# A change to a kernel

A Trainium2 kernel in raw Bass. Each change is traced through the code before it is run; then its result is given, and at the end why.

## The inputs

The reference program's inputs, by name, type and shape:

~~~text
x: float32 [4096, 512]
adj: float32 [4096, 4096]
L0_gnn_W: float32 [512, 512]
L0_gnn_b: float32 [512]
L0_gnn_src_proj: float32 [1, 8, 64]
L0_gnn_trg_proj: float32 [1, 8, 64]
L1_gnn_Wks: float32 [8, 512, 64]
L1_gnn_Wqs: float32 [8, 512, 64]
L1_gnn_Wvs: float32 [8, 512, 64]
L1_gnn_Wo: float32 [8, 64, 512]
~~~

## The kernel

This version passes the check below. Parts that the changes do not touch are left out, as marked.

~~~python
import math
from contextlib import ExitStack
import concourse.bass as bass
from concourse import mybir
F32 = mybir.dt.float32
F16 = mybir.dt.float16
BF16 = mybir.dt.bfloat16
ALU = mybir.AluOpType
ACT = mybir.ActivationFunctionType
AX = mybir.AxisListType
P = 128
N = 4096
F = 512
H = 8
D = 64
HP = H // 2
NT = N // P
KC = F // P
QB = 512
NB = N // QB
SUB = QB // P
# ... lines 22 to 24 left out
DEN = 32
QUAD = P // DEN
QK_SCALE = 256.0
W_SCALE = 256.0
H_SCALE = 16.0
TERMS = ((0, 0), (0, 1), (1, 0))
# ... lines 31 to 36 stand in the diff
def layer0_project(nc, T, DR):
    with ExitStack() as ctx:
        def sb(name, shape, dt=F32):
            return ctx.enter_context(nc.sbuf_tensor(name, shape, dt))
        def pb(name, shape, dt=F32):
            return ctx.enter_context(nc.psum_tensor(name, shape, dt))
        def sem(name):
            return ctx.enter_context(nc.semaphore("a_" + name))
        rows = [sb(f"a_rows{s}", [P, N]) for s in range(SUB)]
        xg = sb("a_xg", [P, SUB, F])
# ... lines 47 to 55 left out
        bias = sb("a_bias", [P, F])
# ... lines 57 to 64 left out
        r_sb = sb("a_r", [H, QB])
# ... lines 66 to 71 stand in the diff
        small = pb("a_small", [P, 3, P])
        tq = small[:, 0, 0:SUB * 2 * H].rearrange("p (s k) -> p s k", s=SUB)
        setup, amp = small[:, 1, 0:KC * 2 * H], small[0:NT, 2, :]
        s_passed = sem("waits_passed")
# ... lines 76 to 91 left out
        s_set = sem("projected_weights")
# ... lines 93 to 96 left out
        s_wv = sem("wv")
# ... lines 98 to 101 left out
        s_vw = sem("v_weighted")
# ... lines 103 to 127 left out
        def in_blocks(eng, body):
            with eng.Fori(0, NB - 1) as g:
                body(g, False)
            body(NB - 1, True)
        @block.gpsimd
        def _(pool):
# ... lines 134 to 148 stand in the diff
        @block.vector
        def _(dve):
            dve.wait_ge(s_set, 1)
            nc.vector.tensor_copy(wpj[:, :, :], setup.rearrange("p (c k) -> p c k", c=KC)).then_inc(s_setc, 1)
            dve.wait_ge(s_set, 2)
# ... lines 154 to 176 left out
            def store_v(g, s):
                dve.wait_ge(s_vp, g * SUB + (s + 1))
                rows = T["V"][:, bass.ds(g * SUB + s, 1), :, :].rearrange("p a h k -> p (a h) k")
                nc.vector.scalar_tensor_tensor(out=rows[:, :, 0:D], in0=vp[s][:, :].rearrange("p (h k) -> p h k", h=H),
                                               scalar=1.0 / (W_SCALE * H_SCALE),
                                               in1=bias[:, :].rearrange("p (h k) -> p h k", h=H),
# ... lines 183 to 189 stand in the diff
                                               op0=ALU.mult, op1=ALU.add).then_inc(s_tc, 1)
# ... lines 191 to 218 left out
        def _(act):
            act.wait_ge(s_w, 16 * 7)
            nc.scalar.activation(wS[:, 0, :, :], wT[:, :, :], ACT.Copy, scale=W_SCALE).then_inc(s_wh, 1)
            act.wait_ge(s_setc, 2)
# ... lines 223 to 229 stand in the diff
            def relu(g):
                act.wait_ge(s_norm, g + 1)
                for s in range(SUB):
                    nc.scalar.activation(h[:, s, :], xg[:, s, :], ACT.Relu, bias=nmr[:, s:s + 1],
                                         scale=rstd[:, s:s + 1]).then_inc(s_h, 1)
            root(0)
            relu(0)
            def body(g, last):
# ... lines 238 to 241 left out
                nc.scalar.activation(st[:, :], stp[:, :], ACT.Identity, bias=bp[:, :],
                                     scale=1.0 / (W_SCALE * H_SCALE)).then_inc(s_st, 1)
                act.wait_ge(s_rout, g * 16 + 16)
                act.wait_ge(s_st, g + 1)
                nc.scalar.activation(r_sb[:, :], st[0:H, :], ACT.Exp, scale=0.99).then_inc(s_r, 1)
                act.wait_ge(s_r, g + 1)
# ... lines 248 to 254 stand in the diff
            in_blocks(act, body)
            act.wait_ge(s_rout, 16 * NB + 16)
        @block.tensor
        def _(pe):
# ... lines 259 to 272 left out
            def body(g, last):
# ... lines 274 to 287 left out
                for s in range(SUB):
# ... lines 289 to 294 left out
                    if s == 1:
                        wait_apart(pe, s_st, g + 1, s_passed)
                        for u in range(SUB):
                            mm = nc.tensor.transpose(tq[:, u, :], st[:, u * P:(u + 1) * P], T["identf"][0:2 * H, 0:2 * H])
                        mm.then_inc(s_tq, 1)
            in_blocks(pe, body)
# ... lines 301 to 323 stand in the diff
        def pb(name, shape, dt=F32):
            return ctx.enter_context(nc.psum_tensor(name, shape, dt))
        def sem(name):
            return ctx.enter_context(nc.semaphore("b_" + name))
        R = sb("b_R", [P, 2, H, QB])
        am = sb("b_am", [P, 2, QB])
# ... lines 330 to 344 stand in the diff
        s_sub = sem("adj_shifted")
        s_exp = sem("adj_exp")
        s_expS = sem("adj_exp_sbuf")
        s_nu = sem("u_negated")
        s_gap = sem("r_over_u")
        s_G = sem("max_of_r_and_u")
        s_P = sem("p_by_vector")
# ... lines 352 to 357 stand in the diff
        s_x = sem("x_in")
# ... lines 359 to 367 left out
        def _(sp):
            def load_r(nb, par):
                sp.dma_start(am[:, par, :], DR["amax"][bass.ds(nb * QB, QB)].partition_broadcast(P)).then_inc(s_am[par], 16)
                for h in range(H):
                    sp.dma_start(R[:, par, h, :], DR["r"][h, bass.ds(nb * QB, QB)].partition_broadcast(P)).then_inc(s_R[par], 16)
            def load_a(nb, k):
# ... lines 374 to 380 stand in the diff
            def body(nb, half, par, first, last):
                for k in range(LOADS):
                    if not (first and k < STAGES):
                        wait_apart(sp, s_exp, nb * NT + (PAIR * (k - STAGES) + PAIR), s_passed)
                        wait_apart(sp, s_expS, nb * NT + (PAIR * (k - STAGES) + PAIR), s_passed)
                    load_a(nb, k)
                    if k == STAGES and not last:
# ... lines 388 to 394 stand in the diff
                            store(nb - 1)
                        sp.dma_start(xg[:, :, :], DR["x"][bass.ds(nb * QB, QB), :].rearrange("(s p) f -> p s f", p=P)).then_inc(s_x, 16)
            each_block(sp, body)
# ... lines 398 to 404 stand in the diff
                if m % PAIR == 0:
                    k = m // PAIR
# ... lines 407 to 429 stand in the diff
                        for ahead in range(SHIFT_AHEAD):
# ... lines 431 to 472 stand in the diff
            each_block(act, body)
            for b in range(BANKS):
# ... lines 475 to 484 stand in the diff
                        dve.wait_ge(s_R[par], half * (16 * H) + 16 * H)
                    dve.wait_ge(s_exp, nb * NT + (m + 1))
                    if not (first and m < P_STEPS):
                        dve.wait_ge(s_used, nb * NT + (m - P_STEPS + 1))
                    for h in range(HV):
# ... lines 490 to 517 stand in the diff
    PAIRS = 2 * HP
    with ExitStack() as ctx:
        def sb(name, shape, dt=F32):
            return ctx.enter_context(nc.sbuf_tensor(name, shape, dt))
        def pb(name, shape, dt=F32):
            return ctx.enter_context(nc.psum_tensor(name, shape, dt))
        def sem(name):
            return ctx.enter_context(nc.semaphore("c_" + name))
        xg = sb("c_xg", [P, SUB, F])
# ... lines 527 to 529 left out
        WS = [sb(f"c_w{x}S", [P, 2, KC, F], F16) for x in "qkv"]
# ... lines 531 to 534 left out
        nmr = sb("c_nmr", [P, SUB])
# ... lines 536 to 542 stand in the diff
        s_passed = sem("waits_passed")
# ... lines 544 to 557 left out
        s_hi = sem("hi")
# ... lines 559 to 564 stand in the diff
        block = ctx.enter_context(nc.Block())
        @block.sync
        def _(sp):
# ... lines 568 to 572 left out
            with sp.Fori(0, NB) as g:
                for j in range(PAIRS):
                    sp.wait_ge(s_lo, g * PAIRS + (j + 1))
                    row, i, to = (j % HP) * P, j % RING, "qk"[j // HP]
                    for half, tile in (("h", hi), ("l", lo)):
                        sp.dma_start(DR[to + half][row:row + P, bass.ds(g * QB, QB)], tile[:, i, :]).then_inc(s_qout[i], 16)
# ... lines 579 to 585 stand in the diff
        def in_blocks(eng, body):
            with eng.Fori(0, NB - 1) as g:
                body(g, False)
            body(NB - 1, True)
# ... lines 590 to 595 stand in the diff
                    wait_apart(pool, s_h, g * SUB + (s + 1), s_passed)
                    pool.dma_start(xg[:, s, :], DR["x1"][bass.ds(g * QB + s * P, P), :]).then_inc(s_x[s], 16)
        @block.vector
        def _(dve):
# ... lines 600 to 620 left out
            def body(g, last):
# ... lines 622 to 625 left out
                for j in range(PAIRS):
# ... lines 627 to 631 left out
                    if not last and j == SUB:
                        aggregate(g + 1)
                    if not last and j == SUB + 1:
# ... lines 635 to 647 stand in the diff
            def relu(g, s):
                if s == 0:
                    act.wait_ge(s_norm, g + 1)
                nc.scalar.activation(h[:, s, :], xg[:, s, :], ACT.Relu, bias=nmr[:, s:s + 1],
                                     scale=rstd[:, s:s + 1]).then_inc(s_h, 1)
# ... lines 653 to 658 left out
            def body(g, last):
# ... lines 660 to 662 left out
                for j in range(PAIRS):
                    act.wait_ge(s_qout[j % RING], g * (32 * PAIRS // RING) + 32 * (j // RING + 1))
                    act.wait_ge(s_qp, g * PAIRS + (j + 1))
                    nc.scalar.activation(hi[:, j % RING, :], qp[j % 2][:, :], ACT.Copy, scale=UNSCALE).then_inc(s_hi, 1)
                    if not last and j == SUB:
                        root(g + 1)
# ... lines 669 to 675 stand in the diff
            in_blocks(act, body)
        @block.tensor
        def _(pe):
            pe.wait_ge(s_ws, 3)
            pe.sem_inc(s_hT, KC)
# ... lines 681 to 708 left out
def layer1_attention(nc, T, DR):
# ... lines 710 to 712 left out
    LAG = 2
    F_RING, H_RING = 4, 8
    H_STEPS = H_RING // 2
    GROUPS = 4
    PER = NT // GROUPS
# ... lines 718 to 720 left out
    CH = N // CW
    CHUNKS = SUB * CH
    M1_USES = HP + SUB
    ROW_OPS = 2 * CH + 3
# ... lines 725 to 731 stand in the diff
    MASK_FLOOR = -32768.0 / EXP_SCALE
    def guards_of(mb):
        def upto(step):
            return GUARDS * min(max(step - FIRST_G + 1, 0), LAST_G - FIRST_G + 1) // (LAST_G - FIRST_G + 1)
# ... lines 736 to 768 left out
    START.append(("crow", 1, uses_))
# ... lines 770 to 777 stand in the diff
    def by_pool(t):
# ... lines 779 to 781 left out
    with ExitStack() as ctx:
        def sb(name, shape, dt=F32):
            return ctx.enter_context(nc.sbuf_tensor(name, shape, dt))
        def pb(name, shape, dt=F32):
            return ctx.enter_context(nc.psum_tensor(name, shape, dt))
        def sem(name):
# ... lines 788 to 794 stand in the diff
        MT = sb("d_MT", [P, NT, QB], BF16)
# ... lines 796 to 799 left out
        PH = sb("d_PH", [P, H_RING, QB], F16)
        PL = sb("d_PL", [P, H_RING, QB], F16)
# ... lines 802 to 822 stand in the diff
        s_passed = sem("waits_passed")
        s_const = sem("const_in")
        s_set = sem("constants_set")
# ... lines 826 to 835 left out
        s_P = sem("exp_done")
# ... lines 837 to 839 left out
        s_G = sem("guard_scores")
        s_gm = sem("guard_max")
        s_cm = sem("row_max")
# ... lines 843 to 852 stand in the diff
        block = ctx.enter_context(nc.Block())
        def load_ka(sp, par, hp):
            for x in range(2):
                row = (2 * hp + x) * D
                sp.dma_start(KA[0:D, par, x, :], DR["kh"][row:row + D, :]).then_inc(s_KA[par][x], 16)
# ... lines 858 to 873 left out
        def load_diagonals(sp, nb):
            for s in range(SUB):
                rows = bass.ds(nb * QB + s * P, P)
                sp.dma_start(dblk[:, s, :], DR["adj"][rows, bass.ds(nb * QB + s * P, P)]).then_inc(s_dblk, 16)
        def load_chunk(sp, nb, ci):
            s, c = divmod(ci, CH)
            sp.dma_start(stage[:, ci % 2, :], DR["adj"][bass.ds(nb * QB + s * P, P), c * CW:(c + 1) * CW]).then_inc(s_stage[ci % 2], 16)
        def chunk_done(ci):
# ... lines 882 to 888 stand in the diff
            for ci in range(2):
# ... lines 890 to 949 left out
        def _(pool):
            pool.sem_inc(s_lowp, PER_RING[1])
            with pool.Fori(0, NB) as nb:
                for t in range(TILES):
                    if by_pool(t):
# ... lines 955 to 962 stand in the diff
                act.wait_ge(s_crow, count)
                nc.scalar.activation(QL[D:P, par, x, :], misc0[D:P, :], ACT.Identity, bias=shift[D:P, :]).then_inc(s_m0, 1)
            def copy_mask(count, m):
                act.wait_ge(s_mtp, count)
# ... lines 967 to 973 stand in the diff
                if what == "mask":
                    copy_mask(k + 1, k)
            def body(nb, first):
                for hp in range(HP):
# ... lines 978 to 985 stand in the diff
# ... lines 986 to 999 left out
            with act.Fori(0, NB - 1) as i:
                body(i + 1, False)
# ... lines 1002 to 1018 stand in the diff
            def mask_chunk(run, nb, ci):
                s, c = divmod(ci, CH)
# ... lines 1021 to 1032 left out
                nc.vector.tensor_tensor(dblk[:, s, :], dblk[:, s, :], T["identf"][:, :], ALU.max).then_inc(s_mk, 1)
# ... lines 1034 to 1039 left out
            def guard(it, gi, mask_count=None):
# ... lines 1041 to 1049 left out
                if c == MC - 1:
# ... lines 1051 to 1054 left out
                    if s == 0 and not (isinstance(it, int) and it == 0 and x == 0):
# ... lines 1056 to 1072 stand in the diff
                dve.wait_ge(s_m1w, nb * M1_USES + (HP + s + 2))
# ... lines 1074 to 1084 stand in the diff
            mask_setup(0)
# ... lines 1086 to 1122 left out
            for x in range(2):
                if not by_pool(TILES - 2 + x):
                    split(nc.vector, dve, NB - 1, TILES - 2 + x)
            for mb in range(NT):
# ... lines 1127 to 1134 stand in the diff
            def guard(it, par, gi, count):
# ... lines 1136 to 1156 left out
            def scores(nb, hp, mb, x):
# ... lines 1158 to 1162 left out
                nc.tensor.matmul(bank, T["identb"][:, :], MT[:, mb, :], start=False, stop=True).then_inc(s_S, 1)
            def products(nb, step):
# ... lines 1165 to 1205 stand in the diff
            for what, k, uses in START:
# ... lines 1207 to 1265 left out
def build(nc, DR):
    with ExitStack() as ctx:
        def sb(name, shape, dt=F32):
            return ctx.enter_context(nc.sbuf_tensor(name, shape, dt))
        T = {
            "identf": sb("identf", [P, P]), "identb": sb("identb", [P, P], BF16),
            "amax": sb("amax", [P, NT]),
        }
# ... lines 1274 to 1286 stand in the diff
    import concourse.bacc as bacc
    from concourse.bass_utils import run_bass_kernel_spmd
    a = {k: np.asarray(v) for k, v in inputs.items()}
# ... lines 1290 to 1293 left out
    arrays = {
        "x": a["x"], "adj": a["adj"], "adjT": a["adj"].T, "W0": a["L0_gnn_W"], "W0T": a["L0_gnn_W"].T,
        "b": a["L0_gnn_b"], "bcol": a["L0_gnn_b"].reshape(KC, P).T, "proj": proj,
# ... lines 1297 to 1303 stand in the diff
    arrays = {f"in_{k}": np.ascontiguousarray(v) for k, v in arrays.items()}
    nc = bacc.Bacc("TRN2", target_bir_lowering=False, num_devices=1)
    DR = {k[3:]: nc.dram_tensor(k, v.shape, mybir.dt.from_np(v.dtype), kind="ExternalInput").ap() for k, v in arrays.items()}
# ... lines 1307 to 1310 left out
~~~

## The check

Each version is built for the chip and then run in the instruction-level simulator with its race detector on. The run must end, and the outputs must be finite and agree with the reference within bounds. A version can fail by a data race, a semaphore race, a deadlock, NaN or inf, wrong values, a read of memory that it has not written, or a refusal by the build. The simulator fills memory that was never written with NaN and refuses most reads of bytes that still belong to an earlier tile.

## Change 1, to the kernel above

~~~diff
--- before.py
+++ after.py
@@ -31,6 +31,8 @@
 C_ROW = 4096.0
 CREDIT = 2 * HP * NT
 T_FLOOR = -70.0
+VK = 2 * D + 2
+VL = D + 2
 def wait_apart(eng, sem, value, passed):
     eng.wait_ge(sem, value)
     eng.sem_inc(passed, 1)
@@ -66,6 +68,7 @@
         am_row = sb("a_am_row", [NT, P])
         tc = sb("a_tc", [P, SUB, H])
         tz = sb("a_tz", [P, SUB, H])
+        w = sb("a_w", [P, SUB, H])
         tp = [pb(f"a_tp{i}", [P, QB]) for i in range(2)]
         vp = [pb(f"a_vp{i}", [P, F]) for i in range(SUB)]
         stp = pb("a_stp", [2 * H, QB])
@@ -134,15 +137,16 @@
             pool.memset(eps[:, :], EPS).then_inc(s_eps, 1)
             pool.sem_inc(s_h, SUB)
             load_x(pool, 0)
+            pool.memset(T["V"][:, :, :, D:D + 2], 0.0).then_inc(s_vw, 1)
             def weigh_v(g, s):
                 pool.wait_ge(s_v, g * SUB + (s + 1 + SUB))
                 rows = T["V"][:, bass.ds(g * SUB + s, 1), :, :].rearrange("p a h k -> p (a h) k")
-                nc.gpsimd.tensor_tensor(rows[:, :, 0:D], rows[:, :, 0:D], rows[:, :, D:D + 1].to_broadcast([P, H, D]),
+                nc.gpsimd.tensor_tensor(rows[:, :, 0:D], rows[:, :, 0:D], w[:, s, :].unsqueeze(2).to_broadcast([P, H, D]),
                                         ALU.mult).then_inc(s_vw, 1)
             def body(g, last):
                 if not last:
                     load_x(pool, g + 1)
-                pool.wait_ge(s_wv, g * 2 + 4)
+                pool.wait_ge(s_wv, g * 4 + 8)
                 for s in range(SUB):
                     weigh_v(g, s)
             in_blocks(pool, body)
@@ -183,7 +187,7 @@
                                                op0=ALU.mult, op1=ALU.add).then_inc(s_v, 1)
             def clamp_t(g):
                 dve.wait_ge(s_tq, g + 1)
-                dve.wait_ge(s_wv, g * 2 + 2)
+                dve.wait_ge(s_wv, g * 4 + 4)
                 nc.vector.tensor_scalar(tc[:, :, :], tq[:, :, H:2 * H], T_FLOOR, None, ALU.max).then_inc(s_tc, 1)
                 dve.wait_ge(s_tc, g * 2 + 1)
                 nc.vector.scalar_tensor_tensor(out=tz[:, :, :], in0=tq[:, :, H:2 * H], scalar=1.0 / 99.0, in1=tc[:, :, :],
@@ -223,7 +227,7 @@
             nc.scalar.activation(wpjS[:, 0, :, :], wpj[:, :, :], ACT.Copy, scale=W_SCALE).then_inc(s_wh, 1)
             act.wait_ge(s_eps, 1)
             act.sem_inc(s_rout, 16)
-            act.sem_inc(s_wv, 2)
+            act.sem_inc(s_wv, 4)
             def root(g):
                 act.wait_ge(s_mv, g * SUB + SUB)
                 nc.scalar.activation(std[:, :], mv[:, :, 1], ACT.Sqrt, bias=eps[:, :]).then_inc(s_std, 1)
@@ -248,7 +252,12 @@
                 act.dma_start(DR["r"][:, bass.ds(g * QB, QB)], r_sb[:, :]).then_inc(s_rout, 16)
                 act.wait_ge(s_tc, g * 2 + 2)
                 nc.scalar.activation(T["u"][:, bass.ds(g * SUB, SUB), :], tc[:, :, :], ACT.Exp, scale=-0.99).then_inc(s_wv, 1)
-                nc.scalar.activation(T["V"][:, bass.ds(g * SUB, SUB), :, D], tz[:, :, :], ACT.Exp, scale=0.99).then_inc(s_wv, 1)
+                act.wait_ge(s_vw, g * SUB + 1)
+                nc.scalar.activation(w[:, :, :], tz[:, :, :], ACT.Exp, scale=0.99).then_inc(s_wv, 1)
+                heads = T["V"][:, bass.ds(g * SUB, SUB), :, :].rearrange("p s (i x) k -> p s i x k", x=2)
+                by_x = tz[:, :, :].rearrange("p s (i x) -> p s i x", x=2)
+                for x in range(2):
+                    nc.scalar.activation(heads[:, :, :, x, D + x], by_x[:, :, :, x], ACT.Exp, scale=0.99).then_inc(s_wv, 1)
                 if not last:
                     root(g + 1)
                     relu(g + 1)
@@ -301,23 +310,17 @@
             pe.wait_ge(s_rank, SUB + NT)
             nc.tensor.transpose(amp, T["amax"][:, :], T["identf"][:, :]).then_inc(s_amp, 1)
 def layer0_attention(nc, T, DR):
-    K = D + 1
     PAIR = 2
     LOADS = NT // PAIR
     STAGES = 4
-    A_RING = 3
+    A_RING = 2
     P_STEPS = 2
-    HV = H - 1
-    LAST_H = H - 1
+    LIFTED = 1
+    HV = H - LIFTED
     SHIFT_AHEAD = 3
-    PER_BANK = QB // K
-    GROUPS = H * SUB
-    BANKS = -(-GROUPS // PER_BANK)
-    COPY_STEP, FIN_STEP, STORE_LOAD = 2, 4, 8
-    def held_by(m):
-        return m - A_RING if m >= A_RING else max(k for k in range(NT) if k % A_RING == m % A_RING) - NT
-    def bank_of(h, s):
-        return divmod(h * SUB + s, PER_BANK)
+    BANKS = HP + 1
+    COPY_STEP, STORE_LOAD = 1, 9
+    TURN_STEPS = (3, 5, 7, 9, 11)
     with ExitStack() as ctx:
         def sb(name, shape, dt=F32):
             return ctx.enter_context(nc.sbuf_tensor(name, shape, dt))
@@ -330,15 +333,19 @@
         stage = sb("b_stage", [P, STAGES, PAIR, QB])
         PT = sb("b_P", [P, P_STEPS, H, QB])
         AS = sb("b_AS", [P, P_STEPS, QB])
-        G = sb("b_G", [P, P_STEPS, QB])
-        nu = sb("b_nu", [P, NT, 1])
-        oS = sb("b_oS", [P, GROUPS, K])
-        rden = sb("b_rden", [P, GROUPS, 1])
-        o = sb("b_o", [P, 2, SUB, D])
+        G = sb("b_G", [P, P_STEPS, LIFTED, QB])
+        nu = sb("b_nu", [P, NT, LIFTED])
+        oT = sb("b_oT", [P, BANKS, QB])
+        rden = sb("b_rden", [P, SUB, HP, 2])
+        o = sb("b_o", [P, 2, SUB, P])
         xg = sb("b_xg", [P, SUB, F])
-        acc = [pb(f"b_acc{i}", [P, QB]) for i in range(BANKS)]
+        acc = [pb(f"b_acc{i}", [P, QB]) for i in range(HP)]
+        den = pb("b_den", [P, QB])
         A = [pb(f"b_A{i}", [P, QB]) for i in range(A_RING)]
+        turned = pb("b_turned", [P, QB])
+        banks = [den, *acc]
         s_passed = sem("waits_passed")
+        s_zero = sem("den_zeroed")
         s_am = [sem(f"amax_in{i}") for i in range(2)]
         s_R = [sem(f"r_in{i}") for i in range(2)]
         s_stage = [sem(f"adj_in{i}") for i in range(STAGES)]
@@ -352,6 +359,7 @@
         s_Pp = sem("p_by_gpsimd")
         s_used = sem("p_used")
         s_copy = sem("acc_copied")
+        s_turn = sem("acc_transposed")
         s_rd = sem("den_inverted")
         s_o = sem("o_scaled")
         s_fin = sem("x1_part_done")
@@ -374,7 +382,7 @@
                 src = DR["adjT"][k * PAIR * P:(k + 1) * PAIR * P, bass.ds(nb * QB, QB)]
                 sp.dma_start(stage[:, k % STAGES, :, :], src.rearrange("(m p) n -> p m n", p=P)).then_inc(s_stage[k % STAGES], 16)
             def store(nb):
-                wait_apart(sp, s_fin, nb * H + 2 * H, s_passed)
+                wait_apart(sp, s_fin, nb * HP + HP, s_passed)
                 sp.dma_start(DR["x1"][bass.ds(nb * QB, QB), :].rearrange("(s p) f -> p s f", p=P), xg[:, :, :]).then_inc(s_out, 16)
                 wait_apart(sp, s_out, nb * 16 + 16, s_passed)
             load_r(0, 0)
@@ -388,7 +396,7 @@
                         if not first:
                             wait_apart(sp, s_sub, nb * NT, s_passed)
                             wait_apart(sp, s_P, nb * (NT * HV), s_passed)
-                            wait_apart(sp, s_gap, nb * NT, s_passed)
+                            wait_apart(sp, s_gap, nb * (NT * LIFTED), s_passed)
                         load_r(nb + 1, 1 - par)
                     if k == STORE_LOAD:
                         if not first:
@@ -398,7 +406,6 @@
             store(NB - 1)
         @block.gpsimd
         def _(pool):
-            pool.sem_inc(s_fin, H)
             def shift_adj(nb, half, par, m):
                 if m == 0:
                     pool.wait_ge(s_am[par], half * 16 + 16)
@@ -407,23 +414,20 @@
                     pool.wait_ge(s_stage[k % STAGES], nb * (16 * LOADS // STAGES) + 16 * (k // STAGES + 1))
                 tile = stage[:, m // PAIR % STAGES, m % PAIR, :]
                 nc.gpsimd.tensor_tensor(tile, tile, am[:, par, :], ALU.subtract).then_inc(s_sub, 1)
-            def add_o(nb, h):
-                if h == 0:
-                    pool.wait_ge(s_rd, nb + 1)
+            def add_o(nb, hp):
+                if hp == 0:
                     pool.wait_ge(s_x, nb * 16 + 16)
-                view = oS[:, h * SUB:(h + 1) * SUB, 0:D]
-                by = rden[:, h * SUB:(h + 1) * SUB, :].to_broadcast([P, SUB, D])
-                nc.gpsimd.tensor_tensor(o[:, h % 2, :, :], view, by, ALU.mult).then_inc(s_o, 1)
-                pool.wait_ge(s_o, nb * H + (h + 1))
-                cols = slice(h * D, (h + 1) * D)
-                nc.gpsimd.tensor_tensor(xg[:, :, cols], xg[:, :, cols], o[:, h % 2, :, :], ALU.add).then_inc(s_fin, 1)
-            def mask_last(nb, m, first):
-                pool.wait_ge(s_G, nb * NT + (m + 1))
+                pool.wait_ge(s_o, nb * HP + (hp + 1))
+                cols = slice(hp * P, (hp + 1) * P)
+                nc.gpsimd.tensor_tensor(xg[:, :, cols], xg[:, :, cols], o[:, hp % 2, :, :], ALU.add).then_inc(s_fin, 1)
+            def mask_lifted(nb, m, first):
                 pool.wait_ge(s_expS, nb * NT + (m + 1))
                 if not (first and m < P_STEPS):
                     pool.wait_ge(s_used, nb * NT + (m - P_STEPS + 1))
-                nc.gpsimd.tensor_tensor(PT[:, m % P_STEPS, LAST_H, :], G[:, m % P_STEPS, :], AS[:, m % P_STEPS, :],
-                                        ALU.mult).then_inc(s_Pp, 1)
+                for i in range(LIFTED):
+                    pool.wait_ge(s_G, nb * (NT * LIFTED) + (m * LIFTED + i + 1))
+                    nc.gpsimd.tensor_tensor(PT[:, m % P_STEPS, HV + i, :], G[:, m % P_STEPS, i, :], AS[:, m % P_STEPS, :],
+                                            ALU.mult).then_inc(s_Pp, 1)
             def body(nb, half, par, first, last):
                 for m in range(NT):
                     if m == 0:
@@ -431,42 +435,43 @@
                             shift_adj(nb, half, par, ahead)
                     if m + SHIFT_AHEAD < NT:
                         shift_adj(nb, half, par, m + SHIFT_AHEAD)
-                    mask_last(nb, m, first)
-                    if not first and FIN_STEP <= m < FIN_STEP + H:
-                        add_o(nb - 1, m - FIN_STEP)
+                    mask_lifted(nb, m, first)
+                    if not first and m - 1 in TURN_STEPS[1:]:
+                        add_o(nb - 1, TURN_STEPS[1:].index(m - 1))
             each_block(pool, body)
-            for h in range(H):
-                add_o(NB - 1, h)
+            for hp in range(HP):
+                add_o(NB - 1, hp)
         @block.scalar
         def _(act):
             act.wait_ge(s_nu, 1)
             def exp_adj(nb, m, first):
                 act.wait_ge(s_sub, nb * NT + (m + 1))
                 if not (first and m < A_RING):
-                    act.wait_ge(s_P, nb * (NT * HV) + (held_by(m) + 1) * HV)
+                    act.wait_ge(s_P, nb * (NT * HV) + (m - A_RING + 1) * HV)
                 tile = stage[:, m // PAIR % STAGES, m % PAIR, :]
                 nc.scalar.activation(A[m % A_RING][:, :], tile, ACT.Exp).then_inc(s_exp, 1)
                 if not (first and m < P_STEPS):
-                    act.wait_ge(s_Pp, nb * NT + (m - P_STEPS + 1))
+                    act.wait_ge(s_Pp, nb * (NT * LIFTED) + (m - P_STEPS + 1) * LIFTED)
                 nc.scalar.activation(AS[:, m % P_STEPS, :], tile, ACT.Exp).then_inc(s_expS, 1)
-            def max_last(nb, half, par, m):
+            def max_lifted(nb, half, par, m):
                 if m == 0:
                     act.wait_ge(s_R[par], half * (16 * H) + 16 * H)
-                slot = G[:, m % P_STEPS, :]
-                nc.scalar.activation(slot, R[:, par, LAST_H, :], ACT.Relu, bias=nu[:, m, :]).then_inc(s_gap, 1)
-                act.wait_ge(s_gap, nb * NT + (m + 1))
-                nc.scalar.activation(slot, slot, ACT.Identity, bias=T["u"][:, m, LAST_H:H]).then_inc(s_G, 1)
+                for i in range(LIFTED):
+                    nc.scalar.activation(G[:, m % P_STEPS, i, :], R[:, par, HV + i, :], ACT.Relu,
+                                         bias=nu[:, m, i:i + 1]).then_inc(s_gap, 1)
+                for i in range(LIFTED):
+                    act.wait_ge(s_gap, nb * (NT * LIFTED) + (m * LIFTED + i + 1))
+                    nc.scalar.activation(G[:, m % P_STEPS, i, :], G[:, m % P_STEPS, i, :], ACT.Identity,
+                                         bias=T["u"][:, m, HV + i:HV + i + 1]).then_inc(s_G, 1)
             def copy_acc(nb, b):
                 if b == 0:
                     act.wait_ge(s_used, nb * NT + NT)
-                    act.wait_ge(s_fin, nb * H + H)
-                groups = slice(b * PER_BANK, min((b + 1) * PER_BANK, GROUPS))
-                size = (groups.stop - groups.start) * K
-                nc.scalar.activation(oS[:, groups, :].rearrange("p g k -> p (g k)"), acc[b][:, 0:size], ACT.Copy).then_inc(s_copy, 1)
+                    act.wait_ge(s_turn, nb * BANKS + BANKS)
+                nc.scalar.activation(oT[:, b, :], banks[b][:, :], ACT.Copy).then_inc(s_copy, 1)
             def body(nb, half, par, first, last):
                 for m in range(NT):
                     exp_adj(nb, m, first)
-                    max_last(nb, half, par, m)
+                    max_lifted(nb, half, par, m)
                     if m == COPY_STEP and not first:
                         for b in range(BANKS):
                             copy_acc(nb - 1, b)
@@ -475,10 +480,20 @@
                 copy_acc(NB - 1, b)
         @block.vector
         def _(dve):
-            nc.vector.tensor_scalar(nu[:, :, :], T["u"][:, :, LAST_H:H], -1.0, None, ALU.mult).then_inc(s_nu, 1)
-            def invert(nb):
-                dve.wait_ge(s_copy, nb * BANKS + BANKS)
-                nc.vector.reciprocal(rden[:, :, :], oS[:, :, D:K]).then_inc(s_rd, 1)
+            nc.vector.memset(den[:, :], 0.0).then_inc(s_zero, 1)
+            nc.vector.tensor_scalar(nu[:, :, :], T["u"][:, :, HV:H], -1.0, None, ALU.mult).then_inc(s_nu, 1)
+            def finish(nb, b):
+                dve.wait_ge(s_turn, nb * BANKS + (b + 1 + BANKS))
+                if b == 0:
+                    view = turned[:, :].rearrange("p (s i j) -> p s i j", s=SUB, i=HP)
+                    nc.vector.reciprocal(rden[:, :, :, :], view[:, :, :, 0:2]).then_inc(s_rd, 1)
+                    return
+                hp = b - 1
+                dve.wait_ge(s_fin, nb * HP + (hp + 3))
+                dve.wait_ge(s_rd, nb + 1)
+                nc.vector.tensor_tensor(o[:, hp % 2, :, :].rearrange("p s (x d) -> p s x d", x=2),
+                                        turned[:, :].rearrange("p (s x d) -> p s x d", s=SUB, x=2),
+                                        rden[:, :, hp, :].unsqueeze(3).to_broadcast([P, SUB, 2, D]), ALU.mult).then_inc(s_o, 1)
             def body(nb, half, par, first, last):
                 for m in range(NT):
                     if m == 0:
@@ -490,28 +505,50 @@
                         nc.vector.scalar_tensor_tensor(out=PT[:, m % P_STEPS, h, :], in0=R[:, par, h, :],
                                                        scalar=T["u"][:, m, h:h + 1], in1=A[m % A_RING][:, :],
                                                        op0=ALU.max, op1=ALU.mult).then_inc(s_P, 1)
-                    if m == COPY_STEP + 1 and not first:
-                        invert(nb - 1)
+                    if not first and m in TURN_STEPS:
+                        finish(nb - 1, TURN_STEPS.index(m))
             each_block(dve, body)
-            invert(NB - 1)
+            for b in range(BANKS):
+                finish(NB - 1, b)
         @block.tensor
         def _(pe):
+            pe.wait_ge(s_zero, 1)
+            pe.sem_inc(s_turn, BANKS)
+            def turn(nb, b):
+                pe.wait_ge(s_copy, nb * BANKS + (b + 1))
+                if b == 1:
+                    pe.wait_ge(s_rd, nb + 1)
+                elif b:
+                    pe.wait_ge(s_o, nb * HP + (b - 1))
+                elif not (isinstance(nb, int) and nb == 0):
+                    pe.wait_ge(s_o, nb * HP)
+                for s in range(SUB):
+                    mm = nc.tensor.transpose(turned[:, s * P:(s + 1) * P], oT[:, b, s * P:(s + 1) * P], T["identf"][:, :])
+                mm.then_inc(s_turn, 1)
             def body(nb, half, par, first, last):
                 for m in range(NT):
                     for h in range(H):
-                        if m == 0 and not first:
-                            pe.wait_ge(s_copy, nb * BANKS + (bank_of(h, SUB - 1)[0] + 1 - BANKS))
-                        if h == LAST_H:
-                            pe.wait_ge(s_Pp, nb * NT + (m + 1))
+                        if m == 0 and h % 2 == 0 and not first:
+                            pe.wait_ge(s_copy, nb * BANKS + (h // 2 + 2 - BANKS))
+                        if h < HV:
+                            pe.wait_ge(s_P, nb * (NT * HV) + (m * HV + h + 1))
                         else:
-                            pe.wait_ge(s_P, nb * (NT * HV) + (m * HV + h + 1))
-                        for s in range(SUB):
-                            b, g = bank_of(h, s)
-                            mm = nc.tensor.matmul(acc[b][:, g * K:(g + 1) * K], PT[:, m % P_STEPS, h, s * P:(s + 1) * P],
-                                                  T["V"][:, m, h, :], start=(m == 0 and g == 0), stop=(m == NT - 1),
-                                                  skip_group_check=True)
+                            pe.wait_ge(s_Pp, nb * (NT * LIFTED) + (m * LIFTED + h - HV + 1))
+                        x = h % 2
+                        nc.tensor.matmul(acc[h // 2][x * D:(x + 1) * D, :], T["V"][:, m, h, 0:D], PT[:, m % P_STEPS, h, :],
+                                         start=(m == 0), stop=(m == NT - 1))
+                    for x in range(2):
+                        for i in range(HP):
+                            h = 2 * i + x
+                            mm = nc.tensor.matmul(den[i * DEN:i * DEN + 2, :], T["V"][:, m, h, D:D + 2], PT[:, m % P_STEPS, h, :],
+                                                  start=(m == 0 and x == 0), stop=(m == NT - 1 and x == 1),
+                                                  tile_position=(0, i * DEN))
                     mm.then_inc(s_used, 1)
+                    if not first and m in TURN_STEPS:
+                        turn(nb - 1, TURN_STEPS.index(m))
             each_block(pe, body)
+            for b in range(BANKS):
+                turn(NB - 1, b)
 def layer1_project(nc, T, DR):
     RING = 4
     UNSCALE = QK_SCALE / (W_SCALE * H_SCALE)
@@ -536,7 +573,7 @@
         eps = sb("c_eps", [P, 1])
         hi = sb("c_hi", [P, RING, QB], F16)
         lo = sb("c_lo", [P, RING, QB], F16)
-        vt = sb("c_vt", [P, SUB, HP, 2, P], F16)
+        vt = sb("c_vt", [P, SUB, H, VK], F16)
         tp = [pb(f"c_tp{i}", [P, QB]) for i in range(KC)]
         qp = [pb(f"c_qp{i}", [P, QB]) for i in range(2)]
         vp = [pb(f"c_vp{i}", [P, F]) for i in range(2)]
@@ -559,6 +596,7 @@
         s_lo = sem("lo")
         s_qout = [sem(f"qk_stored{i}") for i in range(RING)]
         s_vp = sem("v_psum")
+        s_vset = sem("v_constant_column")
         s_vh = sem("v_high")
         s_v = sem("v_split")
         s_vout = sem("v_stored")
@@ -579,7 +617,7 @@
                 for s in range(SUB):
                     sp.wait_ge(s_v, g * SUB + (s + 3))
                     sp.dma_start(DR["v1"][:, bass.ds(g * QB + s * P, P), :].rearrange("h p k -> p h k"),
-                                 vt[:, s, :, :, :].rearrange("p h a k -> p h (a k)")).then_inc(s_vout, 16)
+                                 vt[:, s, :, :].rearrange("p (h a) k -> p h (a k)", a=2)).then_inc(s_vout, 16)
             for i in range(RING):
                 sp.wait_ge(s_qout[i], 32 * (NB * PAIRS // RING + 1))
             sp.wait_ge(s_vout, 16 * SUB * (NB + 1))
@@ -590,6 +628,9 @@
         @block.gpsimd
         def _(pool):
             pool.memset(eps[:, :], EPS).then_inc(s_eps, 1)
+            pool.memset(vt[:, :, :, :], 0.0).then_inc(s_vset, 1)
+            pool.wait_ge(s_vset, 1)
+            pool.memset(vt[:, :, :, D:D + 1], QK_SCALE).then_inc(s_vset, 1)
             pool.sem_inc(s_h, SUB)
             with pool.Fori(0, NB) as g:
                 for s in range(SUB):
@@ -635,13 +676,14 @@
                         norm(g + 1)
                 for s in range(SUB):
                     dve.wait_ge(s_vh, g * SUB + (s + 1))
-                    nc.vector.scalar_tensor_tensor(out=vt[:, s, :, 1, :], in0=vp[s % 2][:, :].rearrange("p (h k) -> p h k", h=HP),
-                                                   scalar=UNSCALE, in1=vt[:, s, :, 0, :], op0=ALU.mult,
+                    nc.vector.scalar_tensor_tensor(out=vt[:, s, :, VL:VK], in0=vp[s % 2][:, :].rearrange("p (h k) -> p h k", h=H),
+                                                   scalar=UNSCALE, in1=vt[:, s, :, 0:D], op0=ALU.mult,
                                                    op1=ALU.subtract).then_inc(s_v, 1)
             in_blocks(dve, body)
         @block.scalar
         def _(act):
             act.wait_ge(s_eps, 1)
+            act.wait_ge(s_vset, 2)
             def root(g):
                 act.wait_ge(s_mv, g * SUB + SUB)
                 nc.scalar.activation(std[:, :], mv[:, :, 1], ACT.Sqrt, bias=eps[:, :]).then_inc(s_std, 1)
@@ -669,7 +711,7 @@
                 act.wait_ge(s_vout, g * (16 * SUB) + 16 * SUB)
                 for s in range(SUB):
                     act.wait_ge(s_vp, g * SUB + (s + 1))
-                    nc.scalar.activation(vt[:, s, :, 0, :], vp[s % 2][:, :].rearrange("p (h k) -> p h k", h=HP), ACT.Copy,
+                    nc.scalar.activation(vt[:, s, :, 0:D], vp[s % 2][:, :].rearrange("p (h k) -> p h k", h=H), ACT.Copy,
                                          scale=UNSCALE).then_inc(s_vh, 1)
                     if not last:
                         relu(g + 1, s)
@@ -725,7 +767,8 @@
     MASK_OPS = 1 + SUB * ROW_OPS
     FIRST_G, LAST_G = 5, 29
     MT_STEP = 10
-    COPY_STEP, SPREAD_STEP, WO_STEP, STORE_STEP = LAG, 3, 11, 28
+    K = D + 1
+    COPY_STEP, NORM_STEP, TURN_STEP, BACK_STEP, WO_STEP, STORE_STEP = LAG, 3, 5, 7, 11, 28
     EXP_SCALE = 1.0 / (QK_SCALE * QK_SCALE * D ** 0.5)
     P_SHIFT = math.log(4096.0) / EXP_SCALE
     MASK_SCALE = 1e16 / EXP_SCALE
@@ -770,8 +813,6 @@
     START += [("mask", m, uses_ + 1 + m - tile_) for m in range(tile_, AHEAD)]
     FIRST_C, LAST_C = (HP - 2) * NT + 20, (HP - 1) * NT + 5
     CHUNK_STEPS = [*range(FIRST_C, FIRST_C + CHUNKS - CH), *range(LAST_C, LAST_C + CH)]
-    def recip_step(hp):
-        return 5 if hp == HP - 1 else 12
     POOL_SLOTS = (0, 1, 2, 3)
     PER_RING = (F_RING - len(POOL_SLOTS), len(POOL_SLOTS))
     SPLITS = tuple(n * TILES // F_RING for n in PER_RING)
@@ -788,7 +829,7 @@
             return ctx.enter_context(nc.semaphore("d_" + name))
         KA = sb("d_KA", [P, 2, 2, N], F16)
         KB = sb("d_KB", [P, 2, N], F16)
-        V = sb("d_V", [P, NT, 2, P], F16)
+        V = sb("d_V", [P, NT, 2, VK], F16)
         QA = sb("d_QA", [P, 2, 2, QB], F16)
         QL = sb("d_QL", [P, 2, 2, QB], F16)
         MR = sb("d_MR", [P, SUB, N], BF16)
@@ -802,21 +843,19 @@
         oN = sb("d_oN", [P, HP, QB])
         wo = sb("d_wo", [P, HP, F])
         xr = sb("d_xr", [P, SUB, F])
-        rb = sb("d_rb", [P, QB])
-        dT = sb("d_dT", [P, QB])
+        oC = sb("d_oC", [P, 2, SUB, K])
+        rd = sb("d_rd", [P, 2, SUB, 1])
+        oR = sb("d_oR", [P, SUB, P])
         junk = sb("d_junk", [P, 2, QB], BF16)
         gm = sb("d_gm", [P, SUB, MC])
         cm = sb("d_cm", [P, SUB])
         dg = sb("d_dg", [P, SUB, P], F16)
         shift = sb("d_shift", [P, 1])
-        scale1 = sb("d_scale1", [P, DEN], F16)
         selc = sb("d_selc", [P, P], F16)
-        seld = sb("d_seld", [P, P])
         idh = sb("d_idh", [P, P], F16)
         sc = [pb(f"d_sc{i}", [P, QB]) for i in range(2)]
         gd = [pb(f"d_gd{i}", [P, QB]) for i in range(2)]
-        acc = pb("d_acc", [P, QB])
-        den = pb("d_den", [P, QB])
+        acc = [pb(f"d_acc{i}", [P, QB]) for i in range(2)]
         misc0 = pb("d_misc0", [P, QB])
         misc1 = pb("d_misc1", [P, QB])
         misc0h = misc0[:, :].bitcast(BF16)
@@ -843,10 +882,10 @@
         s_dg = sem("row_max_diagonal")
         s_crow = sem("max_row")
         s_ac = sem("acc_copied")
-        s_dc = sem("den_copied")
+        s_acv = sem("acc_copied_by_vector")
         s_m1w = sem("misc1_written")
         s_m1 = sem("misc1_read")
-        s_rb = sem("reciprocal")
+        s_rd = sem("reciprocal")
         s_oN = sem("normalised")
         s_x = sem("x1_in")
         s_out = sem("out_stored")
@@ -882,7 +921,7 @@
             return 1 + ROW_OPS * (ci // CH) + 2 * (ci % CH) + 2
         @block.sync
         def _(sp):
-            for tile, name in ((selc, "selc"), (seld, "seld"), (idh, "idh")):
+            for tile, name in ((selc, "selc"), (idh, "idh")):
                 sp.dma_start(tile[:, :], DR[name]).then_inc(s_const, 16)
             sp.dma_start(wo[:, :, :], DR["Wo"].rearrange("(c p) n -> p c n", p=P)).then_inc(s_const, 16)
             load_diagonals(sp, 0)
@@ -955,8 +994,8 @@
                         split(nc.gpsimd, pool, nb, t)
         @block.scalar
         def _(act):
-            act.wait_ge(s_const, 16 * 4)
-            act.wait_ge(s_set, 5)
+            act.wait_ge(s_const, 16 * 3)
+            act.wait_ge(s_set, 4)
             act.sem_inc(s_P, CREDIT)
             act.sem_inc(s_ac, 1)
             def copy_crow(count, par, x):
@@ -967,7 +1006,8 @@
                 nc.scalar.activation(MT[:, m, :], misc0h[:, 0:QB], ACT.Copy).then_inc(s_m0, 1)
             def copy_acc(nb, hp):
                 act.wait_ge(s_used, nb * STEPS + ((hp + 1) * NT + H_STEPS))
-                nc.scalar.activation(oN[:, hp, :], acc[:, :], ACT.Copy).then_inc(s_ac, 1)
+                act.wait_ge(s_oN, nb * HP + (hp + 1))
+                nc.scalar.activation(oC[:, 0, :, :].rearrange("p s k -> p (s k)"), acc[0][:, 0:SUB * K], ACT.Copy).then_inc(s_ac, 1)
             for what, k, _ in START:
                 if what == "crow":
                     copy_crow(k + 1, 0, k)
@@ -978,8 +1018,6 @@
                     for mb in range(NT):
                         if mb == COPY_STEP:
                             if hp:
-                                if hp == 1:
-                                    act.wait_ge(s_m1w, nb * M1_USES + 1)
                                 copy_acc(nb, hp - 1)
                             elif not first:
                                 copy_acc(nb - 1, HP - 1)
@@ -1002,17 +1040,17 @@
             copy_acc(NB - 1, HP - 1)
         @block.vector
         def _(dve):
-            nc.vector.memset(scale1[:, :], QK_SCALE).then_inc(s_set, 1)
             nc.vector.memset(KB[D:P, :, :], 0.0).then_inc(s_set, 1)
             nc.vector.memset(shift[:, :], 0.0).then_inc(s_set, 1)
-            dve.wait_ge(s_set, 3)
+            dve.wait_ge(s_set, 2)
             nc.vector.memset(KB[D:D + 1, :, :], C_ROW).then_inc(s_set, 1)
             nc.vector.memset(shift[D:D + 1, :], P_SHIFT / C_ROW).then_inc(s_set, 1)
-            dve.wait_ge(s_const, 16 * 4)
+            dve.wait_ge(s_const, 16 * 3)
             if PER_RING[0]:
                 dve.sem_inc(s_low, PER_RING[0])
-            dve.sem_inc(s_dc, 1)
+            dve.sem_inc(s_acv, 1)
             dve.sem_inc(s_m1, 1)
+            dve.sem_inc(s_oN, 1)
             def mask_setup(nb):
                 nc.vector.tensor_scalar(brow[:, :], T["amax"][:, bass.ds(nb * SUB, SUB)], 1.0, -1.0,
                                         ALU.max, ALU.add).then_inc(s_mk, 1)
@@ -1056,17 +1094,19 @@
                         dve.wait_ge(s_crow, it * 2 + x)
                     nc.vector.tensor_scalar(dg[:, s, :], idh[:, :], cm[:, s:s + 1], -1.0 / C_ROW,
                                             ALU.mult, ALU.mult).then_inc(s_dg, 1)
-            def copy_den(nb, hp):
+            def copy_acc(nb, hp):
                 dve.wait_ge(s_used, nb * STEPS + ((hp + 1) * NT + H_STEPS))
-                nc.vector.tensor_copy(dT[:, :], den[:, :]).then_inc(s_dc, 1)
-            def reciprocal(nb, hp, k):
+                nc.vector.tensor_copy(oC[:, 1, :, :].rearrange("p s k -> p (s k)"), acc[1][:, 0:SUB * K]).then_inc(s_acv, 1)
+            def normalise(nb, hp):
+                dve.wait_ge(s_ac, nb * HP + (hp + 2))
+                dve.wait_ge(s_acv, nb * HP + (hp + 2))
+                nc.vector.reciprocal(rd[:, :, :, :], oC[:, :, :, D:K]).then_inc(s_rd, 1)
+                dve.wait_ge(s_rd, nb * HP + (hp + 1))
+                nc.vector.tensor_tensor(oR[:, :, :].rearrange("p s (x d) -> p x s d", x=2), oC[:, :, :, 0:D],
+                                        rd[:, :, :, :].to_broadcast([P, 2, SUB, D]), ALU.mult).then_inc(s_oN, 1)
+            def copy_turned(nb, hp):
                 dve.wait_ge(s_m1w, nb * M1_USES + (hp + 2))
-                ins = nc.vector.reciprocal(rb[:, k * P:(k + 1) * P], misc1[:, k * P:(k + 1) * P])
-                ins.then_inc(s_m1 if k == SUB - 1 else s_rb, 1)
-            def normalise(nb, hp):
-                dve.wait_ge(s_m1, nb * M1_USES + (hp + 2))
-                dve.wait_ge(s_ac, nb * HP + (hp + 2))
-                nc.vector.tensor_tensor(oN[:, hp, :], oN[:, hp, :], rb[:, :], ALU.mult).then_inc(s_oN, 1)
+                nc.vector.tensor_copy(oN[:, hp, :], misc1[:, :]).then_inc(s_m1, 1)
             def add_rows(nb, s):
                 if s == 0:
                     dve.wait_ge(s_x, nb * 16 + 16)
@@ -1074,11 +1114,11 @@
                 nc.vector.tensor_tensor(xr[:, s, :], misc1[:, :], xr[:, s, :], ALU.add).then_inc(s_m1, 1)
             def finish(nb, hp, mb):
                 if mb == COPY_STEP:
-                    copy_den(nb, hp)
-                if recip_step(hp) <= mb < recip_step(hp) + SUB:
-                    reciprocal(nb, hp, mb - recip_step(hp))
-                if mb == recip_step(hp) + SUB:
+                    copy_acc(nb, hp)
+                if mb == NORM_STEP:
                     normalise(nb, hp)
+                if mb == BACK_STEP:
+                    copy_turned(nb, hp)
                 s = (mb - WO_STEP - 2) // 3
                 if hp == HP - 1 and (mb - WO_STEP - 2) % 3 == 0 and 0 <= s < SUB:
                     add_rows(nb, s)
@@ -1127,8 +1167,8 @@
                 finish(NB - 1, HP - 1, mb)
         @block.tensor
         def _(pe):
-            pe.wait_ge(s_const, 16 * 4)
-            pe.wait_ge(s_set, 5)
+            pe.wait_ge(s_const, 16 * 3)
+            pe.wait_ge(s_set, 4)
             pe.sem_inc(s_S, CREDIT)
             pe.sem_inc(s_used, H_STEPS)
             pe.sem_inc(s_m1w, 1)
@@ -1165,41 +1205,42 @@
                 hp, mb = divmod(step, NT)
                 if mb == 0:
                     pe.wait_ge(s_ac, nb * HP + (hp + 1))
-                    pe.wait_ge(s_dc, nb * HP + (hp + 1))
+                    pe.wait_ge(s_acv, nb * HP + (hp + 1))
                 if mb % PER == 0:
                     pe.wait_ge(s_V[mb // PER], nb * (16 * HP) + 16 * (hp + 1))
                 pe.wait_ge(s_P, nb * TILES + (CREDIT + 2 * step + 2))
                 first, last = mb == 0, mb == NT - 1
-                for half in range(2):
-                    for x in range(2):
-                        nc.tensor.matmul(acc[x * D:(x + 1) * D, :], V[:, mb, half, x * D:(x + 1) * D],
-                                         PH[:, (2 * step + x) % H_RING, :], start=first and half == 0, stop=False)
+                for x in range(2):
+                    t = 2 * step + x
+                    for s in range(SUB):
+                        rows = PH[:, t % H_RING, s * P:(s + 1) * P]
+                        nc.tensor.matmul(acc[x][:, s * K:(s + 1) * K], rows, V[:, mb, x, 0:K],
+                                         start=first and s == 0, stop=False, skip_group_check=True)
+                        nc.tensor.matmul(acc[x][:, s * K:s * K + D], rows, V[:, mb, x, VL:VK],
+                                         start=False, stop=False, skip_group_check=True)
                 for x in range(2):
                     t = 2 * step + x
                     own = by_pool(t)
                     pe.wait_ge(s_lowp if own else s_low, nb * SPLITS[own] + (PER_RING[own] + split_count(t)))
-                    nc.tensor.matmul(acc[x * D:(x + 1) * D, :], V[:, mb, 0, x * D:(x + 1) * D],
-                                     PL[:, t % H_RING, :], start=False, stop=last)
-                for i in range(QUAD):
-                    x, half = divmod(i, 2)
-                    mm = nc.tensor.matmul(den[i * DEN:(i + 1) * DEN, :], scale1[:, :], (PH, PL)[half][:, (2 * step + x) % H_RING, :],
-                                          start=first, stop=last, tile_position=(0, i * DEN))
+                    for s in range(SUB):
+                        mm = nc.tensor.matmul(acc[x][:, s * K:(s + 1) * K], PL[:, t % H_RING, s * P:(s + 1) * P], V[:, mb, x, 0:K],
+                                              start=False, stop=last, skip_group_check=True)
                 mm.then_inc(s_used, 1)
-            def spread_den(nb, hp):
-                pe.wait_ge(s_dc, nb * HP + (hp + 2))
+            def turn(nb, hp):
+                pe.wait_ge(s_oN, nb * HP + (hp + 2))
                 pe.wait_ge(s_m1, nb * M1_USES + (hp + 1))
-                nc.tensor.matmul(misc1[:, :], seld[:, :], dT[:, :], start=True, stop=True).then_inc(s_m1w, 1)
+                for s in range(SUB):
+                    mm = nc.tensor.transpose(misc1[:, s * P:(s + 1) * P], oR[:, s, :], T["identf"][:, :])
+                mm.then_inc(s_m1w, 1)
             def project_out(nb, s):
-                if s == 0:
-                    pe.wait_ge(s_oN, nb * HP + HP)
                 pe.wait_ge(s_m1, nb * M1_USES + (HP + s + 1))
                 for c in range(HP):
                     mm = nc.tensor.matmul(misc1[:, :], oN[:, c, s * P:(s + 1) * P], wo[:, c, :],
                                           start=(c == 0), stop=(c == HP - 1))
                 mm.then_inc(s_m1w, 1)
             def finish(nb, hp, mb):
-                if mb == SPREAD_STEP:
-                    spread_den(nb, hp)
+                if mb == TURN_STEP:
+                    turn(nb, hp)
                 s = (mb - WO_STEP) // 3
                 if hp == HP - 1 and (mb - WO_STEP) % 3 == 0 and 0 <= s < SUB:
                     project_out(nb, s)
@@ -1274,13 +1315,13 @@
         with ExitStack() as layer0:
             def sb0(name, shape, dt=F32):
                 return layer0.enter_context(nc.sbuf_tensor(name, shape, dt))
-            T["V"] = sb0("V0", [P, NT, H, D + 1])
+            T["V"] = sb0("V0", [P, NT, H, D + 2])
             T["u"] = sb0("u0", [P, NT, H])
             layer0_project(nc, T, DR)
             layer0_attention(nc, T, DR)
         layer1_project(nc, T, DR)
         layer1_attention(nc, T, DR)
-_SCRATCH = [("amax", (N,), F32), ("r", (H, N), F32), ("x1", (N, F), F32), ("v1", (HP, N, 2 * P), F16),
+_SCRATCH = [("amax", (N,), F32), ("r", (H, N), F32), ("x1", (N, F), F32), ("v1", (HP, N, 2 * VK), F16),
             ("qh", (F, N), F16), ("ql", (F, N), F16), ("kh", (F, N), F16), ("kl", (F, N), F16)]
 def kernel(**inputs):
     import numpy as np
@@ -1297,7 +1338,6 @@
         "Wk": a["L1_gnn_Wks"].transpose(1, 0, 2).reshape(F, F), "Wq": a["L1_gnn_Wqs"].transpose(1, 0, 2).reshape(F, F),
         "Wv": a["L1_gnn_Wvs"].transpose(1, 0, 2).reshape(F, F), "Wo": a["L1_gnn_Wo"].reshape(F, F),
         "selc": np.eye(1, P, D, dtype=np.float16).repeat(P, 0),
-        "seld": np.eye(P, dtype=np.float32)[[0, 64]].repeat(D, 0).T + np.eye(P, dtype=np.float32)[[32, 96]].repeat(D, 0).T,
         "idh": np.eye(P, dtype=np.float16),
         "identf": np.eye(P, dtype=np.float32), "identb": np.eye(P, dtype=np.float32).astype(mybir.dt.np(BF16)),
     }
~~~

### Trace

**Step 1. Hunks in order.**
- Constants: `VK = 130`, `VL = 66`.
- Layer 0 projection: new tile `w`; a pool memset of `T["V"][:, :, :, D:D + 2]` incrementing `s_vw`; `weigh_v` multiplies by `w`; `s_wv` goes from 2 to 4 per block, with credit 4; ACT writes `w` and two strided columns of V.
- Layer 0 attention, setup: A ring of 2, four `acc` banks, `den`, `turned`, tiles `oT`, `rden`, `o`; semaphores `s_zero`, `s_turn`.
- Layer 0 attention, engines: SP `store` waits `nb * HP + HP`; pool loses `pool.sem_inc(s_fin, H)`; `add_o` and `mask_lifted` are rewritten; ACT `max_lifted` and `copy_acc`; DVE `finish`; PE `turn` and the transposed products.
- Layer 1 projection: `vt` becomes `[P, SUB, H, VK]`, filled under `s_vset`.
- Layer 1 attention: `seld`, `scale1`, `rb`, `dT` and `den` go; `oC`, `rd`, `oR`, two `acc` banks, `s_acv`, `s_rd` and a `s_oN` credit come in.
- Build: V0 is `D + 2` wide, scratch `v1` is `2 * VK` wide, and `seld` is no longer an input.

**Step 2. Projection credits.** Could `w` or V be read early? ACT adds 4 credits to `s_wv`, then 4 per block (u, w, two columns). For g=0 pool waits 8, all four of block 0; for g=1 it waits 12. DVE's clamp waits 4, then 8, so `tc` and `tz` are rewritten only after their readers. ACT waits `s_vw >= g * SUB + 1`: at g=0 the memset, at g=1 the memset plus four weighings. Reuse of `w` is therefore ordered, and the column writes follow the memset. Column D+x gets the weight of the heads with parity x; the other column stays zero. Any wait on `s_vw` in the omitted lines cannot be seen.

**Step 3. Layer 0 PSUM.** 4 `acc` + `den` + 2 `A` + `turned` = 8 banks of 2 KiB, exactly full. In `acc`, x=0 writes partitions 0–63 and x=1 writes 64–127. Do two starts in one bank erase each other? The Trainium skill's PSUM page makes the zero region bank × written quadrants, so these are apart. In `den`, head pair i owns quadrant i; x=0 starts it at m=0, and x=1 adds its own row while adding zero to the other. Rows 2–31 of each quadrant are never matmul outputs, but `memset(den[:, :], 0.0)` plus `pe.wait_ge(s_zero, 1)` supplies them for the copy. This closes.

**Step 4. A ring and lifted head.** `exp_adj(m)` waits for `(m - 1) * HV` of `s_P`, so tile m−2 has been consumed. For m=0 of block 1 the value is 224 − 7 = 217, meaning tile 30 of block 0, the same slot 0. HV is 7. `s_gap`, `s_G` and `s_Pp` each count one per tile, matching their waits. Nothing is wrong here.

**Step 5. Copy and turn counts.** PE credits `s_turn` with 5. `copy_acc(0, 0)` waits `s_used >= 32` and `s_turn >= 5`, met by the credit. It raises `s_copy` to 5 over five banks. `turn(0, 0)` waits `s_copy >= 1` and transposes the denominators; `s_turn` becomes 6. `finish(0, 0)` waits 0 + 1 + 5 = 6 and inverts; `s_rd` becomes 1. `turn(0, 1)` waits `s_copy >= 2` and `s_rd >= 1`, then brings `s_turn` to 7. The sequence reaches `finish(0, 1)`.

**Step 6. The `s_fin` wait in `finish`.** For nb=0, b=1, hp=0 the `s_turn` wait is 7, satisfied. The next line is `dve.wait_ge(s_fin, nb * HP + (hp + 3))`, asking for 3. Who increments `s_fin`? The printed source is the `add_o` line ending `ALU.add).then_inc(s_fin, 1)`. The old credit, `pool.sem_inc(s_fin, H)`, is removed, and no printed line replaces it.

Could an omitted line hold a credit? Those lines are unchanged from the passing version. There `copy_acc` needed `nb * H + H` before any `add_o`, which the H credits met exactly, and `store(nb)` needed `nb * H + 2 * H`, which is those credits plus (nb+1) × H. A further hidden credit would have made those guards loose. The new `store` asks `nb * HP + HP`, which is the full count with no credit at all.

**Step 7. Can three increments arrive first?** Pool's `add_o(0, 0)` runs in block 1 at m=6, since `TURN_STEPS[1:]` begins at 5. It waits `s_o >= nb * HP + (hp + 1)` = 1. `s_o` is raised only by the `tensor_tensor` in `finish`, which follows the `s_fin` wait on the same queue. So `s_fin` needs `add_o`, `add_o` needs `s_o`, and `s_o` needs `finish` past its `s_fin` wait.

Even one increment cannot come, and the wait asks for three. The ring of two `o` slots would need hp−1 earlier additions at nb=0; the number hp+3 is that plus HP, so it presumes a credit of four. DVE stops in block 1 at m=5. PE then lacks `s_P` for m=6, ACT runs out of A slots, and SP stops on stage reuse. All engines end blocked.

**Step 8. Layer 1 projection.** Pool zeroes `vt`, waits `s_vset >= 1`, then sets column 64 to `QK_SCALE`; ACT waits 2 before writing 0–63. DVE writes 66–129 after `s_vh`. Each pair of heads stores 260 elements, matching `2 * VK`. This closes.

**Step 9. Layer 1 attention.** Each `acc` uses 4 × 65 fp32 = 1040 bytes of one bank. The start on s=0 clears the bank's bits; s=1 to 3 then overwrite their own columns and later matmuls add. `s_const` is 3 × 16 (selc, idh, wo), and `s_set` has four increments after the first wait of 2. `copy_acc` on ACT waits `s_oN >= 1` at first, met by the credit; `normalise(0, 0)` waits 2 on `s_ac` and `s_acv`, each being credit plus one copy. `project_out` waits `s_m1 >= 5` = credit plus four `copy_turned`, which covers the dropped `s_oN` wait.

**Step 10. Weighing.** The one fault found is the missing credit on `s_fin`. It involves no timing: DVE reaches the wait with `s_fin` at 0 on every schedule, and its only producer sits behind it. The other changed places traced close by their counts. The forecast is a hang in layer 0 attention's second block, before any output is stored.

Verdict before the run: it deadlocks (chance of passing: 4 in 100).

### Result

The version deadlocked.

~~~text
DeadlockException: Deadlock detected!
simulate(): machine quiescent with 15 timeline(s) still parked — deadlock:
  Core 0: DVE waits for PL, PL waits for DVE.
  The program has branches, so an instruction said to be still to come may never run.
  Core 0: DVE is stuck at I-4176 (EventSemaphore, just before kernel.py:494): b_x1_part_done (Sem160) is 0 and must be >= 3. PL I-1750 (TensorTensor, kernel.py:422) would add 1, but PL is stuck at it; 15 more instructions would add to it.
  Core 0: PL is stuck at I-1750 (TensorTensor, kernel.py:422): b_o_scaled (Sem159) is 0 and must be >= 1. DVE I-4177 (TensorTensor, kernel.
~~~

## Trying a fix

Steps 6 and 7 found this: DVE's parked `b_x1_part_done` is `s_fin`, 0 against 3, and Pool's `b_o_scaled` is `s_o`, 0 against 1. The wait's `hp + 3` presumes a credit of HP; restoring that also requires `store` to count it.

~~~diff
--- before.py
+++ after.py
@@ -383,5 +383,5 @@
                 sp.dma_start(stage[:, k % STAGES, :, :], src.rearrange("(m p) n -> p m n", p=P)).then_inc(s_stage[k % STAGES], 16)
             def store(nb):
-                wait_apart(sp, s_fin, nb * HP + HP, s_passed)
+                wait_apart(sp, s_fin, nb * HP + 2 * HP, s_passed)
                 sp.dma_start(DR["x1"][bass.ds(nb * QB, QB), :].rearrange("(s p) f -> p s f", p=P), xg[:, :, :]).then_inc(s_out, 16)
                 wait_apart(sp, s_out, nb * 16 + 16, s_passed)
@@ -407,4 +407,5 @@
         @block.gpsimd
         def _(pool):
+            pool.sem_inc(s_fin, HP)
             def shift_adj(nb, half, par, m):
                 if m == 0:
~~~

With credit 4, the first waits in `finish` are 3, 4, 5 and 6: the first two pass, and the third needs the first addition, which frees slot 0. Block 1 starts at 7, three additions done. `store` at 8 still waits for all four additions of block 0. No tile is added. The main risk is a second fault in layer 1, which the hang kept from running; its printed counts close. Chance of passing: 85 in 100.

The patched version passed the check.

The run confirms that the credit of HP with the matching `store` count ends the hang and that layer 1 then runs clean; the patched version was not run on a chip. The patch cures the fault and gives up nothing of the change: both slots of `o` stay in use. The two hunks passed together; no run tested the `store` hunk alone. No other printed wait on `s_fin` needs mending.

## Why change 1 failed

The deciding rule comes from the code: a wait for more than its semaphore holds, whose only increments sit behind it, never ends. In the kernel before the change, the credit of H met the first `s_fin` wait, in `copy_acc`.

A chip would hang too (not run); the Trainium skill's page on debugging hangs lists unsatisfiable semaphore waits as a cause.

The trace in hindsight. The forecast was right. Steps 6 and 7 decided it. Step 6 inferred that no left-out line holds a credit; the message, showing 0, settles that.

Step 9 is false in "`s_set` has four increments after the first wait of 2": two memsets increment before that wait and two after it, four in all, so the final waits of 4 still hold.

Step 2 left the omitted waits on `s_vw` open; the patched version, with those lines the same, ends its run in the simulator. It showed no second fault.

To carry over. When a rewrite changes a semaphore's starting credit or a wait on it, subtract the real increments that can come before the wait from the value it asks for. Any remainder has to be made up, for example by a credit, or by lowering or skipping the wait. Where a credit is given, every other wait that counts on real increments of that semaphore must add it to its value.
